# A change to a kernel

A Trainium2 kernel in Tile for eight cores. Each change is traced through the code before it is run; then its result is given, and at the end why.

## The inputs

From the reference program:

~~~python
kernel_name = 'mk_decoder_postln_d1_seqx_r4_3c2bed'
~~~

The reference program's inputs, by name, type and shape, before any split over the cores:

~~~text
x: bfloat16 [1, 2048, 256]
ctx_1024: bfloat16 [1, 1601, 256]
L0_attn_W_in: bfloat16 [256, 256]
L0_attn_b_in: bfloat16 [256]
L0_attn_log_A: bfloat16 [16, 16]
L0_attn_B_p: bfloat16 [16, 16]
L0_attn_C_p: bfloat16 [16, 16]
L0_attn_W_out: bfloat16 [256, 256]
L0_attn_b_out: bfloat16 [256]
L0_attn_gamma: bfloat16 [256]
L0_attn_beta: bfloat16 [256]
L0_xattn_Wq: bfloat16 [256, 512]
L0_xattn_Wk: bfloat16 [256, 512]
L0_xattn_Wv: bfloat16 [256, 512]
L0_xattn_Wo: bfloat16 [512, 256]
L0_xattn_bo: bfloat16 [256]
L0_ffn_router_w: bfloat16 [16, 256]
L0_ffn_gate_up_proj: bfloat16 [16, 256, 512]
L0_ffn_down_proj: bfloat16 [16, 256, 256]
L0_ffn_shared_gate_w: bfloat16 [1024, 256]
L0_ffn_shared_up_w: bfloat16 [1024, 256]
L0_ffn_shared_down_w: bfloat16 [256, 1024]
~~~

## The kernel

This version passes the check below. Parts that the changes do not touch are left out, as marked.

~~~python
import numpy as np
from concourse import mybir
import concourse.bass as bass
from concourse import masks
F32 = mybir.dt.float32
BF = mybir.dt.bfloat16
FR = mybir.dt.float32r
I32 = mybir.dt.int32
F16 = mybir.dt.float16
A = mybir.ActivationFunctionType
# ... lines 11 to 18 stand in the diff
KB = 705
def input_shard_spec():
    return {
        "x": (None, ("core_a", "core_b", "hbm"), None),
        "L0_xattn_Wk": (None, ("core_a", "core_b")),
        "L0_xattn_Wv": (None, ("core_a", "core_b")),
    }
def _table():
    p = np.arange(128)
    e = np.arange(16.0)
# ... lines 29 to 38 stand in the diff
        cols += v.shape[1]
    return np.ascontiguousarray(np.concatenate(list(t.values()), 1).astype(np.float32)), off
def kernel(tc, ins, outs):
    nc = tc.nc
    ALL = [list(range(8))]
    blob_np, off = _table()
    blob_d = nc.inline_tensor(blob_np, name="tbl_const")
    iota_d = nc.inline_tensor(np.tile(np.arange(NS), (128, 1)).astype(np.float16), name="tbl_iota")
    rt_np = np.zeros((8, 128, 9), np.float32)
    for r in range(8):
        if r:
            rt_np[r, :, r - 1] = 1.0
        rt_np[r, :, 8] = 1.0 if r % 2 == 0 else (np.arange(128) >= 63)
    rt_d = nc.inline_tensor(rt_np, name="tbl_rank")
    from contextlib import ExitStack
    es = ExitStack()
    sb = es.enter_context(tc.sbuf_pool(name="sb", bufs=1))
    wk = es.enter_context(tc.sbuf_pool(name="wk", bufs=2))
    ps = es.enter_context(tc.psum_pool(name="ps", bufs=1))
    def S(name="S"):
        return ps.tile([128, 1024], F32, name=name, tag="S", bufs=2)
    def M(dt=F32, name="M"):
        return ps.tile([128, 512 if dt == F32 else 1024], dt, name=name, tag="M", bufs=4)
    def after(inst, dep):
        tc.add_manual_dep(inst.ins, dep.ins.name, mybir.DependencyInfo(mybir.DependencyClass.Sync, mybir.DependencyReason.DATA), reason="order of loads")
    w2 = lambda n: ins[n][:, :].rearrange("(c p) d -> p c d", p=128)
    ms = es.enter_context(tc.manual_schedule())
    def order(inst, dep):
        tc.add_manual_dep(inst.ins, dep.ins.name, mybir.DependencyInfo(mybir.DependencyClass.NoSync, mybir.DependencyReason.DATA), reason="order")
    def tr(out, in_, ident):
        nc.tensor.transpose(out, in_, ident)
    x_sb = sb.tile([128, 2, 256], BF, name="x_sb")
    win = sb.tile([128, 2, 256], BF, name="win")
    ctx = sb.tile([128, CH, 256], BF, name="ctx", tag="tA")
    rt = sb.tile([128, 9], F32, name="rt")
    rmask = rt[:, 0:8]
    bin_r = sb.tile([1, 256], BF, name="bin_r")
    cols = sb.tile([128, 3, 2], BF, name="cols")
    colv = lambda n: ins[n][:, :].flatten().rearrange("(c p) -> p c", p=128)
    wkk = sb.tile([128, 2, 128], BF, name="wkk")
# ... lines 79 to 85 stand in the diff
    nc.scalar.dma_start(out=win[:], in_=w2("L0_attn_W_in"))
    nc.scalar.dma_start(out=cols[:, 0, :], in_=colv("L0_attn_log_A"))
    nc.scalar.dma_start(out=cols[:, 1, :], in_=colv("L0_attn_B_p"))
    nc.sync.dma_start(out=bin_r[:], in_=ins["L0_attn_b_in"][:].unsqueeze(0))
    pid = nc.sync.partition_id()
    nc.sync.dma_start(out=ctx[:], in_=ins["ctx_1024"][0][bass.ds((pid % 2) * KB, CH * 128)].rearrange("(j p) d -> p j d", p=128))
    nc.sync.dma_start(out=wout[:], in_=w2("L0_attn_W_out"))
    nc.sync.dma_start(out=wkk[:], in_=w2("L0_xattn_Wk"))
    nc.sync.dma_start(out=wqb[:], in_=w2("L0_xattn_Wq"))
    nc.sync.dma_start(out=wv[:], in_=w2("L0_xattn_Wv"))
    nc.sync.dma_start(out=rt[:], in_=rt_d[bass.ds(pid, 1), :, :].rearrange("o p j -> (o p) j"))
    fall = sb.tile([128, 8, 2], F32, name="fall")
    kall = sb.tile([128, 8, CH * 128], BF, name="kall")
    vall = sb.tile([128, 8, CH, 130], BF, name="vall")
    idb = sb.tile([128, 128], BF, name="idb")
    idf = sb.tile([128, 128], F32, name="idf")
    vmine = sb.tile([128, CH, 2, 65], BF, name="vmine")
    masks.make_identity(nc, idb[:])
    cc_ctx = tc.collective(replica_groups=ALL, shared_outs=[fall[:], kall[:], vall[:]], sems=3)
    cc = cc_ctx.__enter__()
# ... lines 106 to 112 stand in the diff
    ones_b = sb.tile([128, 256], BF, name="ones_b")
    nc.vector.memset(ones_b[:], 1.0)
    ones_f = sb.tile([128, 16], F32, name="ones_f")
    nc.vector.memset(ones_f[:], 1.0)
    zero_f = sb.tile([128, 1], F32, name="zero_f")
    nc.vector.memset(zero_f[:], 0.0)
    nhalf = sb.tile([128, 1], F32, name="nhalf")
    nc.vector.memset(nhalf[:], -0.5)
    mean_b = sb.tile([128, 1], BF, name="mean_b")
    nc.vector.memset(mean_b[:], 1.0 / 256)
    ones_r = sb.tile([1, 128], FR, name="ones_r")
    nc.vector.tensor_copy(ones_r[:], ones_b[0:1, 0:128])
    a = sb.tile([128, 2], F32, name="a")
    nc.scalar.activation(a[:], cols[:, 0, :], A.Exp)
    nc.vector.tensor_scalar(a[:], a[:], 1.0, None, OP.add)
    nc.vector.reciprocal(a[:], a[:])
    def warm(n):
        p = M(name="warm")
        for i in range(n):
            nc.tensor.matmul(p[:, 0:256], ones_b[:, 0:128], ones_b[:], start=True, stop=True)
    warm(8)
    xT = sb.tile([128, 2, 256], BF, name="xT")
    winT = sb.tile([128, 2, 256], BF, name="winT")
    for src, dst, eng in ((x_sb, xT, nc.vector.tensor_copy), (win, winT, nc.scalar.copy)):
# ... lines 137 to 152 left out
    inc = cc.remote_dma_broadcast_einops(fall[:], fin[:], remote_sem=sem_f, repeat="R p f -> S p R f")
# ... lines 154 to 172 left out
    nc.scalar.activation(boc[:], bout_r[:], A.Identity, bias=bmean[:])
    apw = sb.tile([128, 2, 256], F32, name="apw")
    for ec in range(2):
        nc.vector.tensor_tensor_scan(apw[:, ec, :], a[:, ec:ec + 1].to_broadcast([128, 256]), zero_f[:].to_broadcast([128, 256]), 1.0, OP.mult, OP.add)
    ctxT = sb.tile([128, 2, CH * 128], BF, name="ctxT", tag="tB")
    for k in range(2):
        p = M(BF)
        for j in range(CH):
            tr(p[:, j * 128:j * 128 + 128], ctx[:, j, k * 128:k * 128 + 128], idb[:])
        nc.scalar.copy(ctxT[:, k, :], p[:, 0:CH * 128])
    kmine = sb.tile([128, CH * 128], BF, name="kmine")
    for o_, n in ((0, 512), (512, 384)):
        p = M()
        for k in range(2):
            nc.tensor.matmul(p[:, 0:n], wkk[:, k, :], ctxT[:, k, o_:o_ + n], start=(k == 0), stop=(k == 1))
        nc.scalar.copy(kmine[:, o_:o_ + n], p[:, 0:n])
    inc = cc.remote_dma_broadcast_einops(kall[:], kmine[:], remote_sem=sem_k, repeat="R p f -> S p R f")
    cc.wait_inc(sem_k, inc, acquire=[kall[:]])
    cs = sb.tile([128, 2, 8], F32, name="cs")
    cj = sb.tile([128, 2, 8], F32, name="cj")
    carry = sb.tile([128, 2], F32, name="carry")
    for ec in range(2):
        nc.vector.tensor_tensor_scan(cs[:, ec, :], apw[:, ec, 255:256].to_broadcast([128, 8]), fall[:, :, ec], 0.0, OP.mult, OP.add)
    for ec in range(2):
# ... lines 197 to 204 stand in the diff
    for c in range(2):
        nc.gpsimd.tensor_tensor(xb[:, c, :], x_sb[:, c, :], bcast[:, 1, :], OP.add)
    nc.gpsimd.tensor_copy(wq[:], wqb[:])
    def layernorm(srcs, dsts):
        stt = wk.tile([128, 2, 6], F32, name="stt")
        mv = wk.tile([128, 2, 2], F32, name="mv")
        rs = wk.tile([128, 2], F32, name="rs")
        for c in range(2):
            nc.vector.bn_stats(stt[:, c, :], srcs[c])
            nc.vector.bn_aggr(mv[:, c, :], stt[:, c, :])
            nc.vector.tensor_scalar(rs[:, c:c + 1], mv[:, c, 1:2], EPS, None, OP.add)
            nc.gpsimd.tensor_tensor(rs[:, c:c + 1], rs[:, c:c + 1], nhalf[:], OP.pow)
        for c in range(2):
            nc.vector.tensor_scalar(dsts[c], srcs[c], mv[:, c, 0:1], rs[:, c:c + 1], OP.subtract, OP.mult)
    CS = [(c, slice(c * 128, c * 128 + 128)) for c in range(2)]
    for c, sl in CS:
        for ec in range(2):
            nc.vector.scalar_tensor_tensor(st[:, ec, sl], apw[:, ec, sl], carry[:, ec:ec + 1], sloc[:, ec, sl], OP.mult, OP.add)
    os_, ss = [], wk.tile([128, 2], F32, name="ss")
    r1s = [wk.tile([128, 256], F32, name="r1") for c in range(2)]
    for c, sl in CS:
        po = M()
        o = po[:, 0:256]
        os_.append(o)
# ... lines 229 to 231 left out
    for c, sl in CS:
# ... lines 233 to 236 left out
    for j0, nj in ((0, 4), (4, 3)):
# ... lines 238 to 243 left out
        if j0 == 0:
            nc.scalar.copy(vmine[:, 0, :, 0:64], pvw[:, 0])
            nc.scalar.mul(vmine[:, 1, :, 0:64], pvw[:, 1], rt[:, 8:9])
            nc.scalar.copy(vmine[:, 2:4, :, 0:64], pvw[:, 2:4])
        else:
            nc.scalar.copy(vmine[:, 4:7, :, 0:64], pvw[:, 0:3])
    nc.gpsimd.tensor_copy(vmine[:, 1, :, 64], rt[:, 8:9].to_broadcast([128, 2]))
    inc = cc.remote_dma_broadcast_einops(vall[:], vmine[:].rearrange("p j h d -> p j (h d)"), remote_sem=sem_v, repeat="R p j f -> S p R j f")
    cc.wait_inc(sem_v, inc, acquire=[vall[:]])
    cc_ctx.__exit__(None, None, None)
    for c, sl in CS:
        nc.vector.scalar_tensor_tensor(r1s[c][:], os_[c], ss[:, c:c + 1], bcast[:, 0, :], OP.mult, OP.mult)
        nc.vector.tensor_tensor(r1s[c][:], r1s[c][:], xb[:, c, :], OP.add)
    layernorm([r[:] for r in r1s], [x1[:, c, :] for c in range(2)])
    for c, sl in CS:
        p = M()
        for k in range(2):
            tr(p[:, k * 128:k * 128 + 128], x1[:, c, k * 128:k * 128 + 128], idf[:])
        nc.scalar.copy(x1T[:, :, sl], p[:, 0:256].rearrange("p (k t) -> p k t", k=2))
    def queries(hp):
        p = M()
        for k in range(2):
            nc.tensor.matmul(p[:, 0:256], wq[:, k, hp * 128:hp * 128 + 128], x1T[:, k, :], start=(k == 0), stop=(k == 1))
        nc.vector.tensor_scalar(qT[:, hp, :], p[:, 0:256], 0.125, None, OP.mult)
    wo = sb.tile([128, 4, 256], FR, name="wo")
# ... lines 269 to 281 stand in the diff
    for g in range(2):
        late.append((wdn[:, 8 * g:8 * g + 8], dn[8 * g:8 * g + 8].rearrange("e (k p) f -> p e k f", p=128)))
    def T(n):
        o, w = off[n]
        return blob[:, o:o + w]
    kr = {}
    def keys(hp, half):
        if half == 0:
            kr[hp] = wk.tile([128, 13 * 128], FR, name="kr")
            return nc.vector.tensor_copy(kr[hp][:, 0:896], kall[:, 2 * hp, :])
        return nc.vector.tensor_copy(kr[hp][:, 896:1664], kall[:, 2 * hp + 1, 128:896])
    gate = None
    attnT = sb.tile([128, 4, 256], FR, name="attnT")
    chunks = [(0, j) for j in range(CH)] + [(1, j) for j in range(1, CH)]
    units = [(hp, i) for hp in range(4) for i in range(13)]
    gate = keys(0, 0)
    queries(0)
    for o_, i_ in late:
        after(nc.sync.dma_start(out=o_, in_=i_), gate)
    pvs = {}
    recs = sb.tile([128, 4, 2, 2, 1], F32, name="recs")
    def finish_heads(hp):
        pv = pvs[hp]
        attn = wk.tile([128, 2, 2, 64], F32, name="attn")
# ... lines 306 to 311 left out
    def heads_T(hp, attn):
        p = M()
        for c in range(2):
            tr(p[:, c * 128:c * 128 + 128], attn[:, c, :, :].rearrange("p h d -> p (h d)"), idf[:])
        nc.vector.tensor_copy(attnT[:, hp, :], p[:, 0:256])
    def scores(u):
        s = S()
        sv = s[:].rearrange("p (h j t) -> p h j t", h=2, j=2)
        pt = wk.tile([128, 2, 2, 256], BF, name="pt", tag="pt", bufs=5)
        for i in range(2):
            hp, ci = units[u + i]
            for h in range(2):
                hs = slice(64 * h, 64 * h + 64)
                nc.tensor.matmul(sv[:, h, i, :], kr[hp][hs, ci * 128:ci * 128 + 128], qT[hs, hp, :], start=True, stop=True)
        nc.scalar.activation(pt[:], sv, A.Exp)
        return pt
    def weighted(u, pt):
        for i in range(2):
            hp, ci = units[u + i]
            if ci == 0:
                pvs[hp] = M(name="pv")
            half, j = chunks[ci]
            for c in range(2):
                for h in range(2):
                    q = (c * 2 + h) * 65
                    nc.tensor.matmul(pvs[hp][:, q:q + 65], pt[:, h, i, c * 128:c * 128 + 128], vall[:, 2 * hp + half, j, h * 65:h * 65 + 65],
                                     start=(ci == 0 and c == 0 and h == 0), stop=(ci == 12), skip_group_check=True)
            if ci == 12:
                done.append((hp, finish_heads(hp)))
# ... lines 341 to 347 stand in the diff
        if i < 16:
            src, dst, k, f0 = (sgn, sun)[i // 8], (sgT, suT)[i // 8], (i // 4) % 2, 2 * (i % 4)
            for f in range(2):
                tr(p[:, f * 128:f * 128 + 128], src[:, f0 + f, k * 128:k * 128 + 128], idb[:])
            nc.vector.tensor_copy(dst[:, k, f0 * 128:f0 * 128 + 256], p[:, 0:256])
        elif i < 24:
            k, f0 = (i // 4) % 2, 2 * (i % 4)
            for f in range(2):
                tr(p[:, f * 128:f * 128 + 128], sdn[:, k, (f0 + f) * 128:(f0 + f) * 128 + 128], idb[:])
            nc.vector.tensor_copy(sdT[:, f0:f0 + 2, k * 128:k * 128 + 128], p[:, 0:256].rearrange("p (f h) -> p f h", f=2))
        else:
            for k in range(2):
# ... lines 360 to 484 stand in the diff
            keys(hp, 1)
            for c in range(2):
                for h in range(2):
                    hs = slice(64 * h, 64 * h + 64)
                    mxs = wk.tile([128, 4], F32, name="mxs")
                    parts = []
                    for b_, (o_, n) in enumerate(((0, 896), (896, 768))):
                        s = S()
                        parts.append((s, o_, n))
                        for q in range(0, n, 512):
                            m = min(512, n - q)
                            nc.tensor.matmul(s[:, q:q + m], qT[hs, hp, c * 128:c * 128 + 128], kr[hp][hs, o_ + q:o_ + q + m], start=True, stop=True)
                        nc.vector.tensor_reduce(mxs[:, b_:b_ + 1], s[:, 0:n], AX.X, OP.max)
                    nc.vector.tensor_tensor(mxs[:, 2:3], mxs[:, 0:1], mxs[:, 1:2], OP.max)
                    nc.vector.tensor_scalar(mxs[:, 3:4], mxs[:, 2:3], -1.0, None, OP.mult)
                    for s, o_, n in parts:
                        e = wk.tile([128, 1024], BF, name="pt", tag="pt", bufs=5)
                        nc.scalar.activation(e[:, 0:n], s[:, 0:n], A.Exp, bias=mxs[:, 3:4])
                        p = M(BF)
                        for i in range(n // 128):
                            tr(p[:, i * 128:i * 128 + 128], e[:, i * 128:i * 128 + 128], idb[:])
                        eT = wk.tile([128, 1024], BF, name="pt", tag="pt", bufs=5)
                        nc.vector.tensor_copy(eT[:, 0:n], p[:, 0:n])
                        for i in range(n // 128):
                            ci = o_ // 128 + i
                            half, j = chunks[ci]
                            if ci == 0 and c == 0 and h == 0:
                                pvs[hp] = M(name="pv")
                            q = (c * 2 + h) * 65
# ... lines 514 to 637 stand in the diff
        for c in range(2):
            (nc.sync, nc.scalar)[c].dma_start(out=dst[c], in_=oall[:, c])
    es.close()
~~~

## The check

Each version is built for the chip and then run in the instruction-level simulator with its race detector on. The run must end, and the outputs must be finite and agree with the reference within bounds. A version can fail by a data race, a semaphore race, a deadlock, NaN or inf, wrong values, a read of memory that it has not written, or a refusal by the build. The simulator fills memory that was never written with NaN and refuses most reads of bytes that still belong to an earlier tile. Tile gives a tile its slot at its first write; tiles of one tag take their slots in the order in which the code first writes them, while other ready work may be reordered; a deadlock over slots is found when the kernel is built. The race detector takes semaphore waits and drains, with what follows from them, as order. Queue order serves between TensorE's matmuls and transposes, except in the row-tile case below; on another engine it does not order a compute instruction's write after an earlier compute instruction's read, whatever the distance. It also counts as data races, when nothing orders them, two engines on one PSUM bank and 32-partition quadrant, reads included; two matmuls from different row tiles of one tiling mode into one bank and quadrant; and two Pool instructions in which different Q7 cores both read or both write the same 16 partitions, the cores being counted from each operand's start partition. A wait on an engine's compute instruction covers its earlier compute instructions. Most reads of SBUF or PSUM bytes last written under another tensor's name are refused, padding included.

## Change 1, to the kernel above

~~~diff
--- before.py
+++ after.py
@@ -11,8 +11,8 @@
 OP = mybir.AluOpType
 AX = mybir.AxisListType
 EPS = 1e-5
-W = 64
-NX = 3
+W = 32
+NX = 7
 NW = 16 + NX
 NS = NW * W
 CH = 7
@@ -29,10 +29,11 @@
     t = {}
     t["U"] = (p[:, None] < p[None, :]).astype(np.float32)
     t["pri"] = np.tile(16.0 - e, (128, 2))
-    t["thr"] = np.tile(np.repeat(W * np.arange(1, 4), 16), (128, 1))
-    t["eid"] = np.tile(e - 15.0, (128, 1))
-    t["jid"] = np.tile(np.repeat(np.arange(3.0), 16), (128, 1))
-    t["sid"] = p[:, None] + 128.0 * np.arange(10)[None, :]
+    t["thr"] = np.tile(np.repeat(W * np.arange(1, NX + 1), 16), (128, 1))
+    j = np.arange(NX)[:, None]
+    t["jid"] = np.tile((j + 15 - e[None, :15]).reshape(-1), (128, 1))
+    t["jwt"] = np.tile(np.broadcast_to(16.0 ** (j % 4), (NX, 15)).reshape(-1), (128, 1))
+    t["sid"] = p[:, None] + 128.0 * np.arange(6)[None, :]
     off, cols = {}, 0
     for n, v in t.items():
         off[n] = (cols, v.shape[1])
@@ -79,7 +80,7 @@
     wv = sb.tile([128, 2, 128], BF, name="wv")
     wout = sb.tile([128, 2, 256], BF, name="wout")
     bout_r = sb.tile([1, 256], BF, name="bout_r")
-    bcast = sb.tile([128, 3, 256], BF, name="bcast")
+    bcast = sb.tile([128, 2, 256], BF, name="bcast")
     wqb = sb.tile([128, 2, 512], BF, name="wqb")
     wob = sb.tile([128, 4, 256], BF, name="wob")
     nc.scalar.dma_start(out=x_sb[:], in_=ins["x"][0].rearrange("(c p) d -> p c d", p=128))
@@ -106,7 +107,7 @@
     sem_f, sem_k, sem_v = cc.sems
     nc.gpsimd.dma_start(out=cols[:, 2, :], in_=colv("L0_attn_C_p"))
     nc.gpsimd.dma_start(out=bout_r[:], in_=ins["L0_attn_b_out"][:].unsqueeze(0))
-    for i, n in ((1, "L0_attn_beta"), (0, "L0_attn_gamma"), (2, "L0_xattn_bo")):
+    for i, n in ((1, "L0_attn_beta"), (0, "L0_attn_gamma")):
         nc.gpsimd.dma_start(out=bcast[:, i, :], in_=ins[n][:].partition_broadcast(128))
     nc.gpsimd.memset(vmine[:, :, :, 64:65], 1.0)
     nc.gpsimd.tensor_copy(idf[:], idb[:])
@@ -197,8 +198,7 @@
         nc.vector.scalar_tensor_tensor(cj[:, ec, :], cs[:, ec, :], 1.0, rmask, OP.mult, OP.mult, accum_out=carry[:, ec:ec + 1])
     st = sb.tile([128, 2, 256], FR, name="st")
     x1 = sb.tile([128, 2, 256], F32, name="x1")
-    x1b = sb.tile([128, 2, 256], F32, name="x1b")
-    x1T = sb.tile([128, 2, 256], FR, name="x1T", tag="tD")
+    x1T = sb.tile([128, 2, 256], FR, name="x1T")
     qT = sb.tile([128, 4, 256], FR, name="qT")
     xb = sb.tile([128, 2, 256], F32, name="xb", tag="tE")
     wq = sb.tile([128, 2, 512], FR, name="wq", tag="tC")
@@ -269,13 +269,19 @@
     blob = sb.tile([128, blob_np.shape[1]], F32, name="blob")
     iota = sb.tile([128, NS], F16, name="iota")
     rw = sb.tile([16, 256], BF, name="rw")
+    bo_b = sb.tile([1, 256], BF, name="bo_b")
+    bo_r = sb.tile([1, 256], FR, name="bo_r")
+    idr = sb.tile([128, 128], FR, name="idr")
+    onr = sb.tile([128, 128], FR, name="onr")
+    neg_f = sb.tile([128, 16], F32, name="neg_f")
+    einv = sb.tile([128, 2], F32, name="einv")
     sgn = sb.tile([128, 8, 256], BF, name="sgn", tag="sgn")
     sun = sb.tile([128, 8, 256], BF, name="sun")
     sdn = sb.tile([128, 2, 1024], BF, name="sdn")
     wgu = sb.tile([128, 16, 2, 512], BF, name="wgu")
     wdn = sb.tile([128, 16, 2, 256], BF, name="wdn")
     gu, dn = ins["L0_ffn_gate_up_proj"], ins["L0_ffn_down_proj"]
-    late = [(wob[:], w2("L0_xattn_Wo")), (rw[:], ins["L0_ffn_router_w"][:, :]), (sgn[:], w2("L0_ffn_shared_gate_w")), (sun[:], w2("L0_ffn_shared_up_w")),
+    late = [(bo_b[:], ins["L0_xattn_bo"][:].unsqueeze(0)), (wob[:], w2("L0_xattn_Wo")), (rw[:], ins["L0_ffn_router_w"][:, :]), (sgn[:], w2("L0_ffn_shared_gate_w")), (sun[:], w2("L0_ffn_shared_up_w")),
             (sdn[:], w2("L0_ffn_shared_down_w")), (blob[:], blob_d[:, :]), (iota[:], iota_d[:, :])]
     for g in range(4):
         late.append((wgu[:, 4 * g:4 * g + 4], gu[4 * g:4 * g + 4].rearrange("e (k p) f -> p e k f", p=128)))
@@ -341,7 +347,7 @@
     sgT = sb.tile([128, 2, 1024], BF, name="sgT")
     suT = sb.tile([128, 2, 1024], BF, name="suT")
     sdT = sb.tile([128, 8, 256], BF, name="sdT")
-    rwT = sb.tile([128, 2, 16], F32, name="rwT")
+    rwT = sb.tile([128, 2, 16], FR, name="rwT")
     u_b = sb.tile([128, 128], BF, name="u_b")
     def prep(i):
         p = M(BF)
@@ -360,125 +366,94 @@
                 tr(p[:, k * 16:k * 16 + 16], rw[:, k * 128:k * 128 + 128], idb[0:16, 0:16])
             nc.vector.tensor_copy(rwT[:].rearrange("p a b -> p (a b)"), p[:, 0:32])
             nc.gpsimd.tensor_copy(u_b[:], T("U"))
-    done = []
-    waiting = [scores(0), scores(2)]
-    keys(0, 1)
-    pieces = iter(range(25))
-    for u in range(0, 52, 2):
-        ready = list(done)
-        done.clear()
-        if u < 48:
-            waiting.append(scores(u + 4))
-        weighted(u, waiting.pop(0))
-        for hp_, at in ready:
-            heads_T(hp_, at)
-        hp, ci = units[u]
-        if u in (2, 4, 6):
-            queries(u // 2)
-        if hp < 3 and ci in (4, 5):
-            keys(hp + 1, 0)
-        if hp < 3 and ci in (6, 7):
-            keys(hp + 1, 1)
-        if u == 6:
-            nc.gpsimd.tensor_copy(wo[:], wob[:])
-            for c in range(2):
-                nc.gpsimd.tensor_tensor(x1b[:, c, :], x1[:, c, :], bcast[:, 2, :], OP.add)
-        if u >= 8 and not ready:
-            for _ in range(2 if u >= 22 and u % 4 == 0 else 1):
-                i = next(pieces, None)
-                if i is not None:
-                    prep(i)
-    for i in pieces:
-        prep(i)
-    for hp_, at in done:
-        heads_T(hp_, at)
     x2 = sb.tile([128, 2, 256], F32, name="x2", tag="tE")
     x2b = sb.tile([128, 2, 256], BF, name="x2b")
-    x2Tf = sb.tile([128, 2, 256], F32, name="x2Tf", tag="tD")
+    x2r = sb.tile([128, 2, 256], FR, name="x2r")
     x2T = sb.tile([128, 2, 256], BF, name="x2T")
-    pl = M(name="pl")
-    mm = lambda o, l, r, s0, s1: nc.tensor.matmul(o, l, r, start=s0, stop=s1, skip_group_check=True)
-    pout = M(name="pout")
     hsh = sb.tile([128, 8, 256], BF, name="hsh", tag="sgn")
     mx = sb.tile([128, 2, 1], F32, name="mx")
     eq = sb.tile([128, 2, 16], F32, name="eq")
     vm = sb.tile([128, 2, 1], F32, name="vm")
     oh = sb.tile([128, 2, 16], BF, name="oh")
     sc = sb.tile([128, 2, 1], F32, name="sc")
-    pc = M(name="pc")
-    g3 = sb.tile([128, 3, 16], F32, name="g3")
-    nx = sb.tile([128, 16], F32, name="nx")
-    cum = sb.tile([128, 16], F32, name="cum")
-    d1 = sb.tile([128, 16], F32, name="d1")
-    pr = sb.tile([128, 2, 16], F32, name="pr")
-    pd = sb.tile([128, 2, 16], F32, name="pd")
-    sm = sb.tile([128, 6, 2], F32, name="sm")
-    perm = sb.tile([128, 2, NS], BF, name="perm", tag="tA")
-    slot = sm[:, 5, :]
-    def to_slots():
-        r1s = [wk.tile([128, 256], F32, name="r1") for c in range(2)]
+    pl = None
+    mm = lambda o, l, r, s0, s1: nc.tensor.matmul(o, l, r, start=s0, stop=s1, skip_group_check=True)
+    okr = sb.tile([128, 16], F32, name="okr")
+    okc = sb.tile([128, 1], F32, name="okc")
+    unsafe = sb.tile([1, 1], I32, name="unsafe")
+    rfl = recs[:].rearrange("p a b c o -> p (a b c o)")
+    def residual(po):
         for c, sl in CS:
-            po = M()
-            for hp in range(4):
-                nc.tensor.matmul(po[:, 0:256], attnT[:, hp, sl], wo[:, hp, :], start=(hp == 0), stop=(hp == 3))
-            nc.vector.tensor_tensor(r1s[c][:], po[:, 0:256], x1b[:, c, :], OP.add)
-        layernorm([r[:] for r in r1s], [x2[:, c, :] for c in range(2)])
+            mm(po[:, c * 256:c * 256 + 256], ones_r[:], bo_r[:], c == 0, False)
+            for k in range(2):
+                mm(po[:, c * 256 + k * 128:c * 256 + k * 128 + 128], x1T[:, k, sl], idr[:], False, False)
+    def project(po, hp, cs=(0, 1)):
+        for c in cs:
+            mm(po[:, c * 256:c * 256 + 256], attnT[:, hp, c * 128:c * 128 + 128], wo[:, hp, :], False, hp == 3)
+    def shared(i, on_pool=True):
+        s = S()
+        for w_, b in ((sgT, 0), (suT, 512)):
+            for f in range(2):
+                for k in range(2):
+                    mm(s[:, b + f * 256:b + f * 256 + 256], w_[:, k, (2 * i + f) * 128:(2 * i + f) * 128 + 128], x2T[:, k, :], k == 0, k == 1)
+        sg = wk.tile([128, 512], BF, name="sg", tag="pt", bufs=5)
+        nc.scalar.activation(sg[:], s[:, 0:512], A.Silu)
+        dst = hsh[:, 2 * i:2 * i + 2, :].rearrange("p a b -> p (a b)")
+        if on_pool:
+            up = wk.tile([128, 512], BF, name="up", tag="pt", bufs=5)
+            nc.scalar.copy(up[:], s[:, 512:1024])
+            nc.gpsimd.tensor_tensor(dst, sg[:], up[:], OP.mult)
+        else:
+            nc.vector.tensor_tensor(dst, sg[:], s[:, 512:1024], OP.mult)
+    def to_experts(po, check):
+        nonlocal pl
+        pos = [po[:, c * 256:c * 256 + 256] for c in range(2)]
+        stt = wk.tile([128, 2, 6], F32, name="stt")
+        mv = wk.tile([128, 2, 2], F32, name="mv")
+        rs = wk.tile([128, 2], F32, name="rs")
+        for c in range(2):
+            nc.vector.bn_stats(stt[:, c, :], pos[c])
+            nc.vector.bn_aggr(mv[:, c, :], stt[:, c, :])
+            nc.vector.tensor_scalar(rs[:, c:c + 1], mv[:, c, 1:2], EPS, None, OP.add)
+            nc.gpsimd.tensor_tensor(rs[:, c:c + 1], rs[:, c:c + 1], nhalf[:], OP.pow)
+        if check:
+            nc.vector.tensor_scalar(okr[:], rfl, 1e-25, None, OP.is_ge)
+            nc.vector.scalar_tensor_tensor(okr[:], rfl, 1e25, okr[:], OP.is_le, OP.mult, accum_out=okc[:])
+        for c in range(2):
+            nc.vector.tensor_scalar(x2[:, c, :], pos[c], mv[:, c, 0:1], rs[:, c:c + 1], OP.subtract, OP.mult)
+        warm(14)
+        if pl is None:
+            pl = M(name="pl")
         for c, sl in CS:
             p = M()
             for k in range(2):
                 tr(p[:, k * 128:k * 128 + 128], x2[:, c, k * 128:k * 128 + 128], idf[:])
             pk = p[:, 0:256].rearrange("p (k t) -> p k t", k=2)
-            nc.vector.tensor_copy(x2Tf[:, :, sl], pk)
-            nc.scalar.copy(x2T[:, :, sl], x2Tf[:, :, sl])
+            nc.vector.tensor_copy(x2r[:, :, sl], pk)
+            nc.scalar.copy(x2T[:, :, sl], pk)
             nc.gpsimd.tensor_copy(x2b[:, c, :], x2[:, c, :])
-            for k in range(2):
-                nc.tensor.matmul(pl[:, c * 16:c * 16 + 16], x2Tf[:, k, sl], rwT[:, k, :], start=(k == 0), stop=(k == 1))
-        def shared(i):
-            s = S()
-            for w_, b in ((sgT, 0), (suT, 512)):
-                for f in range(2):
-                    for k in range(2):
-                        nc.tensor.matmul(s[:, b + f * 256:b + f * 256 + 256], w_[:, k, (2 * i + f) * 128:(2 * i + f) * 128 + 128], x2T[:, k, :], start=(k == 0), stop=(k == 1))
-            sg = wk.tile([128, 512], BF, name="sg", tag="pt", bufs=5)
-            up = wk.tile([128, 512], BF, name="up", tag="pt", bufs=5)
-            nc.scalar.activation(sg[:], s[:, 0:512], A.Silu)
-            nc.scalar.copy(up[:], s[:, 512:1024])
-            nc.gpsimd.tensor_tensor(hsh[:, 2 * i:2 * i + 2, :].rearrange("p a b -> p (a b)"), sg[:], up[:], OP.mult)
+        for c, sl in CS:
+            for k in range(2):
+                mm(pl[:, c * 16:c * 16 + 16], x2r[:, k, sl], rwT[:, k, :], c == 0 and k == 0, k == 1)
+        if check:
+            mm(pl[0:1, 96:97], okc[:], ones_f[:, 0:1], False, True)
+            nc.vector.tensor_scalar(unsafe[:], pl[0:1, 96:97], 2047.5, None, OP.is_lt)
         pri = T("pri").rearrange("p (c e) -> p c e", c=2)
         plv = pl[:, 0:32].rearrange("p (c e) -> p c e", c=2)
         b16 = lambda ap: ap.to_broadcast([128, 2, 16])
         nc.vector.tensor_reduce(mx[:, :, 0], plv, AX.X, OP.max)
+        nc.gpsimd.tensor_tensor(sc[:, :, 0], einv[:], mx[:, :, 0], OP.pow)
         nc.vector.tensor_tensor(eq[:], plv, b16(mx[:]), OP.is_equal)
         nc.vector.tensor_tensor(eq[:], eq[:], pri, OP.mult)
         nc.vector.tensor_reduce(vm[:, :, 0], eq[:], AX.X, OP.max)
         nc.vector.tensor_tensor(oh[:], pri, b16(vm[:]), OP.is_equal)
-        nc.scalar.activation(sc[:], mx[:], A.Tanh, scale=0.5)
         shared(0)
         ob1 = ones_b[:, 0:128]
-        mm(pc[:, 0:16], ob1, oh[:, 0, :], True, False)
-        mm(pc[:, 0:16], ob1, oh[:, 1, :], False, True)
-        mm(pc[:, 16:32], u_b[:], oh[:, 0, :], False, True)
-        mm(pc[:, 32:48], ob1, oh[:, 0, :], False, False)
-        mm(pc[:, 32:48], u_b[:], oh[:, 1, :], False, True)
-        shared(1)
-        nc.vector.tensor_tensor(g3[:], pc[:, 0:16].unsqueeze(1).to_broadcast([128, 3, 16]), T("thr").rearrange("p (k e) -> p k e", k=3), OP.is_gt)
-        nc.vector.tensor_reduce(nx[:], g3[:].rearrange("p k e -> p e k"), AX.X, OP.add)
-        nc.vector.tensor_tensor_scan(cum[:], ones_f[:], nx[:], 0.0, OP.mult, OP.add)
-        nc.vector.tensor_tensor(d1[:], cum[:], nx[:], OP.subtract)
-        nc.vector.tensor_tensor(d1[:], d1[:], T("eid"), OP.subtract)
-        nc.vector.tensor_tensor(pd[:], d1[:].unsqueeze(1).to_broadcast([128, 2, 16]), oh[:], OP.mult)
-        nc.vector.tensor_reduce(sm[:, 1, :], pd[:], AX.X, OP.add)
-        nc.vector.tensor_tensor(pr[:], pc[:, 16:48].rearrange("p (c e) -> p c e", c=2), oh[:], OP.mult)
-        nc.vector.tensor_reduce(sm[:, 0, :], pr[:], AX.X, OP.add)
-        nc.vector.tensor_scalar(sm[:, 2, :], vm[:, :, 0], -float(W), 16.0 * W, OP.mult, OP.add)
-        nc.vector.scalar_tensor_tensor(sm[:, 3, :], sm[:, 0, :], float(W), sm[:, 1, :], OP.is_ge, OP.mult)
-        nc.vector.tensor_tensor(sm[:, 4, :], sm[:, 0, :], sm[:, 2, :], OP.add)
-        nc.vector.scalar_tensor_tensor(sm[:, 5, :], sm[:, 3, :], float(W), sm[:, 4, :], OP.mult, OP.add)
-        nc.vector.tensor_scalar(sc[:], sc[:], 0.5, 0.5, OP.mult, OP.add)
-        for c in range(2):
-            nc.vector.tensor_scalar(perm[:, c, :], iota[:], slot[:, c:c + 1], sc[:, c, :], OP.is_equal, OP.mult)
-        shared(2)
-        shared(3)
+        mm(pl[:, 32:48], ob1, oh[:, 0, :], False, False)
+        mm(pl[:, 32:48], ob1, oh[:, 1, :], False, True)
+        mm(pl[:, 48:64], u_b[:], oh[:, 0, :], False, True)
+        mm(pl[:, 64:80], ob1, oh[:, 0, :], False, False)
+        mm(pl[:, 64:80], u_b[:], oh[:, 1, :], False, True)
     def row_max_attention():
         for hp in range(4):
             keys(hp, 0)
@@ -514,124 +489,237 @@
                             nc.tensor.matmul(pvs[hp][:, q:q + 65], eT[:, i * 128:i * 128 + 128], vall[:, 2 * hp + half, j, h * 65:h * 65 + 65],
                                              start=(ci == 0 and c == 0 and h == 0), stop=(ci == 12), skip_group_check=True)
             heads_T(hp, finish_heads(hp))
-    to_slots()
-    okr = sb.tile([128, 16], F32, name="okr")
-    okc = sb.tile([128, 1], F32, name="okc")
-    unsafe = sb.tile([1, 1], I32, name="unsafe")
-    rfl = recs[:].rearrange("p a b c o -> p (a b c o)")
-    nc.vector.tensor_scalar(okr[:], rfl, 1e-25, None, OP.is_ge)
-    nc.vector.scalar_tensor_tensor(okr[:], rfl, 1e25, okr[:], OP.is_le, OP.mult, accum_out=okc[:])
-    pf = M(name="pf")
-    nc.tensor.matmul(pf[0:1, 0:1], okc[:], ones_f[:, 0:1], start=True, stop=True)
-    nc.vector.tensor_scalar(unsafe[:], pf[0:1, 0:1], 2047.5, None, OP.is_lt)
+    done = []
+    waiting = [scores(0), scores(2)]
+    keys(0, 1)
+    pieces = iter(range(25))
+    po = None
+    for u in range(0, 52, 2):
+        ready = list(done)
+        done.clear()
+        if u < 48:
+            waiting.append(scores(u + 4))
+        weighted(u, waiting.pop(0))
+        for hp_, at in ready:
+            heads_T(hp_, at)
+        hp, ci = units[u]
+        if u in (2, 4, 6):
+            queries(u // 2)
+        if hp < 3 and ci in (4, 5):
+            keys(hp + 1, 0)
+        if hp < 3 and ci in (6, 7):
+            keys(hp + 1, 1)
+        if u == 6:
+            nc.gpsimd.tensor_copy(wo[:], wob[:])
+            nc.gpsimd.tensor_copy(bo_r[:], bo_b[:])
+            nc.gpsimd.tensor_copy(idr[:], idb[:])
+            nc.gpsimd.tensor_copy(onr[:], ones_b[:, 0:128])
+            nc.gpsimd.memset(neg_f[:], -1.0)
+            nc.gpsimd.memset(einv[:], float(np.exp(-1.0)))
+        if u >= 8 and not ready:
+            for _ in range(2 if u >= 22 and u % 4 == 0 else 1):
+                i = next(pieces, None)
+                if i is not None:
+                    prep(i)
+        if u == 46:
+            for i in pieces:
+                prep(i)
+            po = M(name="po")
+            residual(po)
+        if u == 48:
+            for hp_ in range(3):
+                project(po, hp_)
+    nc.scalar.activation(okc[:], zero_f[:], A.Silu)
+    (hp_, at), = done
+    p = M()
+    for c in range(2):
+        tr(p[:, c * 128:c * 128 + 128], at[:, c, :, :].rearrange("p h d -> p (h d)"), idf[:])
+        nc.vector.tensor_copy(attnT[:, 3, c * 128:c * 128 + 128], p[:, c * 128:c * 128 + 128])
+    project(po, 3)
+    to_experts(po, True)
     flag = nc.values_load(unsafe[0:1, 0:1], min_val=0, max_val=1)
     with tc.If(flag != 0, preferred_fallthrough_block=False):
         row_max_attention()
-        to_slots()
-    xe = sb.tile([1, 3, 16], F32, name="xe")
-    xs = sb.tile([1, 4], F32, name="xs")
-    xi = sb.tile([1, 4], I32, name="xi")
-    nc.vector.tensor_tensor(xe[:], cum[0:1, :].unsqueeze(1).to_broadcast([1, 3, 16]), T("jid")[0:1].rearrange("p (k e) -> p k e", k=3), OP.is_le)
-    nc.vector.tensor_reduce(xs[:, 0:3], xe[:], AX.X, OP.add)
-    nc.vector.tensor_scalar(xi[:, 0:3], xs[:, 0:3], 15.0, None, OP.min)
-    vflat = vall[:].rearrange("p a b c -> p (a b c)")
-    wgx = vflat[:, 0:3072].rearrange("p (j k f) -> p j k f", j=NX, k=2)
-    wdx = vflat[:, 3072:4608].rearrange("p (j k f) -> p j k f", j=NX, k=2)
-    ys = vflat[:, 4608:7168].rearrange("p (q f) -> p q f", q=10)
-    evs = [nc.sync.value_load(xi[0:1, j:j + 1], min_val=0, max_val=15) for j in range(NX)]
-    for j in range(NX):
-        nc.sync.dma_start(out=wgx[:, j], in_=gu[bass.ds(evs[j], 1)].rearrange("o (k p) f -> p (o k) f", p=128))
-    for j in range(NX):
-        nc.sync.dma_start(out=wdx[:, j], in_=dn[bass.ds(evs[j], 1)].rearrange("o (k p) f -> p (o k) f", p=128))
+        po2 = M(name="po")
+        residual(po2)
+        for hp_ in range(4):
+            project(po2, hp_)
+        to_experts(po2, False)
+    g3 = sb.tile([128, NX, 16], F32, name="g3")
+    nx = sb.tile([128, 16], F32, name="nx")
+    cum = sb.tile([128, 16], F32, name="cum")
+    d1 = sb.tile([128, 16], F32, name="d1")
+    pr = sb.tile([128, 2, 16], F32, name="pr")
+    pd = sb.tile([128, 2, 16], F32, name="pd")
+    sm = sb.tile([128, 8, 2], F32, name="sm")
+    perm = sb.tile([128, 2, NS], BF, name="perm", tag="tA")
+    permT = sb.tile([128, 6, 256], BF, name="permT", tag="tB")
+    slotm, slot = sm[:, 4, :], sm[:, 7, :]
+    SM = 16 * W
+    SX = NX * W
+    V = nc.vector
+    V.tensor_scalar(sm[:, 2, :], vm[:, :, 0], -float(W), 16.0 * W, OP.mult, OP.add)
+    V.tensor_scalar(sc[:], sc[:], 1.0, None, OP.add)
+    V.tensor_tensor(pr[:], pl[:, 48:80].rearrange("p (c e) -> p c e", c=2), oh[:], OP.mult)
+    V.reciprocal(sc[:], sc[:])
+    V.tensor_reduce(sm[:, 0, :], pr[:], AX.X, OP.add)
+    V.tensor_tensor(g3[:], pl[:, 32:48].unsqueeze(1).to_broadcast([128, NX, 16]), T("thr").rearrange("p (k e) -> p k e", k=NX), OP.is_gt)
+    V.tensor_scalar(sm[:, 1, :], sm[:, 0, :], float(W), 4096.0, OP.is_ge, OP.mult)
+    V.tensor_tensor(sm[:, 3, :], sm[:, 0, :], sm[:, 2, :], OP.add)
+    V.tensor_reduce(nx[:], g3[:].rearrange("p k e -> p e k"), AX.X, OP.add)
+    V.tensor_tensor(slotm, sm[:, 3, :], sm[:, 1, :], OP.add)
+    V.tensor_tensor_scan(cum[:], neg_f[:], nx[:], 16.0, OP.add, OP.add)
+    for h in range(2):
+        for c in range(2):
+            V.tensor_scalar(perm[:, c, h * 256:h * 256 + 256], iota[:, h * 256:h * 256 + 256], slotm[:, c:c + 1], sc[:, c, :], OP.is_equal, OP.mult)
+    V.tensor_tensor(d1[:], cum[:], nx[:], OP.subtract)
+    xe = sb.tile([1, NX, 15], F32, name="xe")
+    xs = sb.tile([1, 2], F32, name="xs")
+    xi = sb.tile([1, 2], I32, name="xi")
+    jid = T("jid")[0:1].rearrange("p (k e) -> p k e", k=NX)
+    jwt = T("jwt")[0:1].rearrange("p (k e) -> p k e", k=NX)
+    V.tensor_tensor(xe[:], cum[0:1, 0:15].unsqueeze(1).to_broadcast([1, NX, 15]), jid, OP.is_le)
+    V.tensor_tensor(pd[:], d1[:].unsqueeze(1).to_broadcast([128, 2, 16]), oh[:], OP.mult)
+    for i, (a_, b_) in enumerate(((0, 4), (4, NX))):
+        V.scalar_tensor_tensor(xe[:, a_:b_], xe[:, a_:b_], 1.0, jwt[:, a_:b_], OP.mult, OP.mult, accum_out=xs[:, i:i + 1])
+    V.tensor_reduce(sm[:, 5, :], pd[:], AX.X, OP.add)
+    V.tensor_copy(xi[:], xs[:])
+    V.scalar_tensor_tensor(sm[:, 6, :], sm[:, 0, :], float(W), sm[:, 5, :], OP.is_ge, OP.mult)
+    V.scalar_tensor_tensor(slot, sm[:, 6, :], float(W), sm[:, 3, :], OP.mult, OP.add)
+    for c in range(2):
+        V.tensor_scalar(perm[:, c, SM:NS], iota[:, SM:NS], slot[:, c:c + 1], sc[:, c, :], OP.is_equal, OP.mult)
     dg = sb.tile([128, 2, 128], FR, name="dg")
-    onr = sb.tile([128, 128], FR, name="onr")
-    nc.gpsimd.tensor_copy(onr[:], ones_b[:, 0:128])
+    for c in range(2):
+        V.tensor_scalar(dg[:, c, :], idf[:], slot[:, c:c + 1], None, OP.mult)
     srow = sb.tile([128, 256], F16, name="srow")
-    p = M()
-    for c in range(2):
-        nc.gpsimd.tensor_scalar(dg[:, c, :], idf[:], slot[:, c:c + 1], None, OP.mult)
-        nc.tensor.matmul(p[:, c * 128:c * 128 + 128], onr[:], dg[:, c, :], start=True, stop=True)
-    nc.scalar.copy(srow[:], p[:, 0:256])
-    permT = sb.tile([128, 10, 256], BF, name="permT", tag="tB")
     kflat = kall[:].rearrange("p a b -> p (a b)")
-    xsT = kflat[:, 0:2 * NS].rearrange("p (k s) -> p k s", k=2)
-    hT = kflat[:, 2 * NS:4 * NS].rearrange("p (k s) -> p k s", k=2)
-    gw = lambda w, k, f: (wgu[:, w] if w < 16 else wgx[:, w - 16])[:, k, f * 128:f * 128 + 128]
-    dw = lambda w, k: (wdn[:, w] if w < 16 else wdx[:, w - 16])[:, k, :]
-    span = lambda g: (list(range(4 * g, min(4 * g + 4, NW))), 4 * g * W, (min(4 * g + 4, NW) - 4 * g) * W)
-    def gather(g):
-        ws, o_, n = span(g)
+    kview = lambda o, n: kflat[:, o:o + 2 * n].rearrange("p (k s) -> p k s", k=2)
+    xsT, hT, xsX = kview(0, SM), kview(2 * SM, SM), kview(4 * SM, SX)
+    hTX = kview(4 * SM + 2 * SX, 1024)
+    nc.gpsimd.memset(hTX, 0.0)
+    ys = vall[:].rearrange("p a b c -> p (a b c)")[:, 0:6 * 256].rearrange("p (q f) -> p q f", q=6)
+    pout = None
+    def gather(dst, o_, n, eng):
         p = M()
         for k in range(2):
             for c in range(2):
-                nc.tensor.matmul(p[:, k * 256:k * 256 + n], x2b[:, c, k * 128:k * 128 + 128], perm[:, c, o_:o_ + n], start=(c == 0), stop=(c == 1))
-        nc.scalar.copy(xsT[:, :, o_:o_ + n], p[:].rearrange("p (k s) -> p k s", k=2)[:, :, 0:n])
+                mm(p[:, k * 256:k * 256 + n], x2b[:, c, k * 128:k * 128 + 128], perm[:, c, o_:o_ + n], c == 0, c == 1)
+        eng(dst, p[:].rearrange("p (k s) -> p k s", k=2)[:, :, 0:n])
     def gate_up(g):
-        ws, o_, n = span(g)
         s = S()
-        for i, w in enumerate(ws):
+        for i in range(8):
+            w = 8 * g + i
             for f in range(4):
                 q = f * 256 + i * W
                 for k in range(2):
-                    nc.tensor.matmul(s[:, q:q + W], gw(w, k, f), xsT[:, k, w * W:w * W + W], start=(k == 0), stop=(k == 1), skip_group_check=True)
+                    mm(s[:, q:q + W], wgu[:, w, k, f * 128:f * 128 + 128], xsT[:, k, w * W:w * W + W], k == 0, k == 1)
         sv = s[:].rearrange("p (f s) -> p f s", f=4)
         sg = wk.tile([128, 2, 256], BF, name="sg2", tag="pt", bufs=5)
-        nc.scalar.activation(sg[:, :, 0:n], sv[:, 0:2, 0:n], A.Silu)
-        nc.vector.tensor_tensor(hT[:, :, o_:o_ + n], sg[:, :, 0:n], sv[:, 2:4, 0:n], OP.mult)
+        nc.scalar.activation(sg[:], sv[:, 0:2], A.Silu)
+        V.tensor_tensor(hT[:, :, g * 256:g * 256 + 256], sg[:], sv[:, 2:4], OP.mult)
     def down(g):
-        ws, o_, n = span(g)
-        p = M()
-        for i, w in enumerate(ws):
-            b = (i % 2) * 64
-            for k in range(2):
-                nc.tensor.matmul(p[b:b + 64, (i // 2) * 256:(i // 2) * 256 + 256], hT[:, k, w * W:w * W + W], dw(w, k), start=(k == 0), stop=(k == 1), skip_group_check=True)
-        if len(ws) == 4:
-            nc.vector.tensor_copy(ys[:, 2 * g:2 * g + 2, :], p[:].rearrange("p (q h) -> p q h", q=2))
-        else:
-            nc.vector.tensor_copy(ys[:, 8, :], p[:, 0:256])
-            nc.vector.tensor_copy(ys[0:64, 9, :], p[0:64, 256:512])
-    def scatter(g):
-        for q in (2 * g, 2 * g + 1):
-            m = 128 if q < 9 else 64
-            for c in range(2):
-                mm(pout[:, c * 256:c * 256 + 256], permT[0:m, q, c * 128:c * 128 + 128], ys[0:m, q, :], False, q == 9)
-    def permute_back(qs):
-        for q in qs:
-            nc.vector.tensor_scalar(permT[:, q, :], srow[:], T("sid")[:, q:q + 1], None, OP.is_equal)
-    gather(0)
-    gather(1)
+        p = M()
+        for b in range(2):
+            for k in range(2):
+                for i in range(4):
+                    w = 8 * g + 4 * b + i
+                    mm(p[32 * i:32 * i + 32, b * 256:b * 256 + 256], hT[:, k, w * W:w * W + W], wdn[:, w, k, :], k == 0, k == 1)
+                yield
+        (nc.scalar.copy, V.tensor_copy)[g](ys[:, 2 * g:2 * g + 2, :], p[:].rearrange("p (q h) -> p q h", q=2))
+    XG = ((0, 1, 2, 3), (4, 5, 6))
+    def gate_up_x():
+        s = S()
+        for j in range(NX):
+            for f in range(4):
+                q = f * 256 + j * W
+                for k in range(2):
+                    mm(s[:, q:q + W], wgu[:, bass.ds(ex[j], 1), k, f * 128:f * 128 + 128].rearrange("p o f -> p (o f)"), xsX[:, k, j * W:j * W + W], k == 0, k == 1)
+                    yield
+        sv = s[:].rearrange("p (f s) -> p f s", f=4)
+        sg = wk.tile([128, 2, 256], BF, name="sg2", tag="pt", bufs=5)
+        nc.scalar.activation(sg[:, :, 0:SX], sv[:, 0:2, 0:SX], A.Silu)
+        for g in range(2):
+            n = len(XG[g])
+            o_ = lambda ap: ap[:, :, g * 128:g * 128 + n * W].rearrange("p k (j s) -> p k j s", j=n)
+            for k in range(2):
+                V.tensor_tensor(diag(k, g, n), o_(sg[:])[:, k], o_(sv[:, 2:4])[:, k], OP.mult)
+    def diag(k, g, n):
+        o = 4 * SM + 2 * SX + k * 1024 + g * 512
+        return kflat[:, o:o + n * 160].rearrange("p (j s) -> p j s", j=n)[:, :, 0:W]
+    def down_x():
+        p = M()
+        for g in range(2):
+            for i, j in enumerate(XG[g]):
+                for k in range(2):
+                    mm(p[:, g * 256:g * 256 + 256], hTX[:, k, j * 128:j * 128 + 128], wdn[:, bass.ds(ex[j], 1), k, :].rearrange("p o f -> p (o f)"), g == 0 and i == 0 and k == 0, i == len(XG[g]) - 1 and k == 1)
+                    yield
+        V.tensor_copy(ys[:, 4, :], p[:, 0:256])
+        nc.scalar.copy(ys[:, 5, :], p[:, 256:512])
+    def scatter(qs, last=False):
+        for c in range(2):
+            for q in qs:
+                m = 128
+                mm(pout[:, c * 256:c * 256 + 256], permT[0:m, q, c * 128:c * 128 + 128], ys[0:m, q, :], False, last and q == 5)
+                yield
+    def shared_down(fs):
+        for c in range(2):
+            for f in fs:
+                mm(pout[:, c * 256:c * 256 + 256], hsh[:, f, c * 128:c * 128 + 128], sdT[:, f, :], False, False)
+                yield
+    def shared_one(f):
+        p = M()
+        for w_, b in ((sgT, 0), (suT, 256)):
+            for k in range(2):
+                mm(p[:, b:b + 256], w_[:, k, f * 128:f * 128 + 128], x2T[:, k, :], k == 0, k == 1)
+                yield
+        sg = wk.tile([128, 256], BF, name="sg1", tag="pt", bufs=5)
+        nc.scalar.activation(sg[:], p[:, 0:256], A.Silu)
+        V.tensor_tensor(hsh[:, f, :], sg[:], p[:, 256:512], OP.mult)
+    def pout_start():
+        nonlocal pout
+        pout = M(name="pout")
+        for c, sl in CS:
+            for k in range(2):
+                mm(pout[:, c * 256 + k * 128:c * 256 + k * 128 + 128], x2r[:, k, sl], idr[:], c == 0 and k == 0, False)
+                yield
+    def slot_rows():
+        p = M()
+        for c in range(2):
+            mm(p[:, c * 128:c * 128 + 128], onr[:], dg[:, c, :], True, True)
+            yield
+        nc.scalar.copy(srow[:], p[:, 0:256])
+        for q in range(6):
+            V.tensor_scalar(permT[:, q, :], srow[:], T("sid")[:, q:q + 1], None, OP.is_equal)
+    def merge(slow, fast, n):
+        fast = iter(fast)
+        for _ in slow:
+            for _ in range(n):
+                next(fast, None)
+        for _ in fast:
+            pass
+    def chain(*gs):
+        for g in gs:
+            yield from g
+    shared(1)
+    warm(4)
+    gather(xsT[:, :, 0:256], 0, 256, nc.scalar.copy)
+    gather(xsT[:, :, 256:512], 256, 256, nc.scalar.copy)
     gate_up(0)
-    permute_back((0, 1, 2, 3))
-    for c in range(2):
-        for f in range(8):
-            mm(pout[:, c * 256:c * 256 + 256], hsh[:, f, c * 128:c * 128 + 128], sdT[:, f, :], c == 0 and f == 0, False)
-    gather(2)
+    gather(xsX, SM, SX, nc.scalar.copy)
+    ex = []
+    for i, n in ((0, 4), (1, NX - 4)):
+        v = nc.tensor.value_load(xi[0:1, i:i + 1], min_val=0, max_val=16 ** n - 1)
+        ex += [(v >> (4 * j)) & 15 for j in range(n)]
     gate_up(1)
-    permute_back((4, 5, 6))
-    down(0)
-    gather(3)
-    gate_up(2)
-    permute_back((7, 8, 9))
-    down(1)
-    gather(4)
-    scatter(0)
-    gate_up(3)
-    down(2)
-    scatter(1)
-    gate_up(4)
-    down(3)
-    scatter(2)
-    down(4)
-    scatter(3)
-    scatter(4)
+    merge(chain(shared_one(4), shared_one(5), down(0), shared_one(6), shared_one(7), down(1), pout_start(), slot_rows(), shared_down(range(0, 4))), gate_up_x(), 1)
+    merge(chain(scatter((0, 1, 2, 3)), shared_down(range(4, 8))), down_x(), 1)
+    for _ in scatter((4, 5), True):
+        pass
     ob = sb.tile([128, 2, 256], BF, name="ob")
     oall = sb.tile([128, 2, 8, 256], BF, name="oall", tag="tC")
     dst = outs[0][0].rearrange("(r c p) d -> c p r d", c=2, p=128)
     with tc.collective(replica_groups=ALL, shared_outs=[oall[:]], sems=2) as cc:
-        r1s = [wk.tile([128, 256], F32, name="r1") for c in range(2)]
-        for c in range(2):
-            nc.vector.tensor_tensor(r1s[c][:], pout[:, c * 256:c * 256 + 256], x2[:, c, :], OP.add)
-        layernorm([r[:] for r in r1s], [ob[:, c, :] for c in range(2)])
+        layernorm([pout[:, c * 256:c * 256 + 256] for c in range(2)], [ob[:, c, :] for c in range(2)])
         for c in range(2):
             inc = cc.remote_dma_broadcast_einops(oall[:, c], ob[:, c, :], remote_sem=cc.sems[c], repeat="R p f -> S p R f")
             cc.wait_inc(cc.sems[c], inc, acquire=[oall[:, c]])
~~~

### Trace

1. Hunks in order.
 - W=32, NX=7: NW=23, NS=736, and the slot indices change.
 - Tables: `thr` is 112 wide, `jid`/`jwt` 105 each, `sid` 6; `eid` goes.
 - `bcast` shrinks to two rows; `L0_xattn_bo` moves to `bo_b`/`bo_r`.
 - `x1T` leaves tag tD; `x1b` goes.
 - New tiles are `idr`, `onr`, `neg_f`, `einv`, `x2r`; `rwT` becomes FR.
 - The attention loop moves below the helpers, and `po` (tag M) accumulates residual and projection.
 - `to_experts` keeps logits, safety count and expert counts in one bank `pl`.
 - Extra experts are read in place through TensorE registers, `wgx`/`wdx` go, and `hTX` becomes a block-diagonal area inside `kall`.
 - `pout` starts with x2, and generators interleave the tail.

2. Are seven extra windows enough? An expert with n tokens needs floor((n-1)/32) extras. Over 256 tokens the sum is at most floor(255/32)=7, which fits NX=7. `thr` is 32..224 with `is_gt`: n=256 gives 7, n=32 gives 0.

3. Scan: state = (state - 1) + nx, from 16. So cum_e = 15 - e + C_e, with C inclusive, and `d1 = cum - nx` is 15 - e + exclusive count, the old `eid` form. The slot for rank r≥32 is r + 32e + 32(15-e+excl) = 512 + (r-32) + 32·excl. The first extra lands at 512 and the last below 736. Main slots use `slotm`, where r≥32 adds 4096, beyond any iota entry under 512. F16 holds integers to 2048 exactly.

4. Expert ids: `cum[0:1, 0:15] <= j+15-e` is C_e ≤ j. Counting e=0..14 gives at most 15, so the old min is built in. Weights 16^(j%4) give at most 65535 for j=0..3 and 4095 for j=4..6, exact in fp32 and equal to the declared `max_val`. `(v >> (4 * j)) & 15` yields 0..15, inside `wgu`'s 16. Whether the builder derives that bound from shift and mask is not shown. It is the main unknown for a refusal.

5. `residual`: the first matmul has start only at c=0. The Trainium skill's PSUM page says `first_mm` clears the bits of the whole bank over the written quadrants. M=128, so all four are cleared. At c=1 the bias matmul with start False finds clear bits and overwrites; the two identity matmuls then add x1. Is the K=1 bias beside K=128 a row-tile conflict? Both c use the same K=1 tile, and a K=128 matmul belongs to another tiling mode, so the listed race does not apply. `ones_r` and `bo_r` are FR on one partition; `bo_r` is written at u==6 from `bo_b`, first in `late`.

6. Projection: at u=48 hp 0..2 are read. hp2 ends in `weighted(38)` and `heads_T` runs at u=40, so `attnT[:, 2]` exists. hp3 ends in `weighted(50)`; `done` was cleared at that trip's start, so the one-element unpack holds. Tag M at u=46 holds `pv` of hp3 and `po`, leaving two slots for temporaries.

7. `pl`: logits start at c=0,k=0. `pl[0:1, 96:97]` with start False is the first write to its column after that start, so it finds clear bits and overwrites. Columns 32..47 and 64..79 each overwrite then add; 48..63 gets one write. Could VectorE's reads of `plv` meet these PE writes? It is one tile and one bank, and Tile serialises any same-bank pair of engines. The count matmuls also need `oh`, which follows those reads. In the branch a second start clears the bits again. `pl` is first written before the If, so it is not a tile of the branch.

8. Two engines read one bank in `nc.vector.tensor_copy(x2r..., pk)` with `nc.scalar.copy(x2T..., pk)`, and in `down_x`'s two evacuations. A read-read pair collides per the PSUM page, but each pair is within one tile, so the same bank tracking orders it.

9. Gate: `einv` pow mx is exp(-mx); plus 1 and reciprocal give the sigmoid. `einv` is set on Pool at u==6, `mx` is SBUF, so Pool touches no PSUM. Router logits now use FR operands. The Trainium skill does not say how much FR rounds; x2 already carries bf16 probabilities, keys and values, so near ties were exposed before.

10. `down(g)`: i=0..3 write `p[32i:32i+32]`, column tiles 0/32/64/96, K=128 each, so one row tile. For b=0 the k=0 starts clear quadrant i only, then k=1 adds. The b=1 starts clear again after b=0 is complete. `ys[:, 2g+b]` row 32i+s is slot 256g+128b+32i+s, agreeing with `sid`.

11. `hTX` begins at 4·512+2·224=2496 and ends at 4544, under 8·896=7168. `diag` puts window i of a group at i·160 = i·128+32i. For g=0 that is 0,160,320,480, the last ending at 512. For k=1,g=1 the start is 4032 and the view ends at 4512. `memset(hTX, 0.0)` precedes in code, so every column `down_x` reads is written, under `kall`'s own name. Window j's product lands on rows 32i, zeros elsewhere; rows 96..127 of `ys[:, 5]` are written zeros. `down_x` starts once, and g=1 columns find clear bits.

12. Does the memset or `xsT` overwrite `kall` while keys still read it? `keys` and `row_max_attention` come earlier in code and Tile tracks that tile. The same goes for `vall` under `ys`.

13. Interleave: the slow chain yields 4+4+2+4+4+2+4+2+8=34 times and `gate_up_x` has 56 steps; the rest drain after. Only `gate_up_x` holds an S slot there. M holds `pout` and one temporary. `pout` first starts in `pout_start`, before `shared_down`. hsh rows 0..3 come from `shared(0)`, `shared(1)`, and 4..7 from `shared_one`, all before `shared_down(range(4, 8))`. `pout` is released only after later M tiles are written, but tag M has four slots and the temporaries use the others, so no slot cycle.

14. hsh shares tag sgn: all `prep` pieces are issued by u=46, before `shared(0)`. `x1T`, `bo_r`, `idr` and `attnT` survive into the branch. Space: `x1b` (2 KiB) leaves and `perm`, `permT`, `iota`, `bcast` shrink, roughly paying for `x2r`, `idr`, `bo_r`.

15. `okc` is written by the Silu warm-up, then by the accumulator output. The order is tracked, and the later value is what the count uses.

16. Weighing: indices, written bits, banks and slots all close on printed lines. The riskiest new access is the TensorE register-indexed read of `wgu`/`wdn`, closed by `& 15` and the 16 entries of those tiles. A builder refusal of that expression ranks first among remaining risks, then FR routing differences. The forecast is a pass.

Verdict before the run: it passes the check (chance of passing: 72 in 100).

### Result

The version passed the check.

## Why change 1 passed

A near version read memory that it had not written, or went out of bounds:

~~~text
concourse.bass_interp.WorkerFailure: Worker process crashed during simulation: 1 (exit code 1), 2 (exit code 1), 3 (exit code 1), 4 (exit code 1), 5 (exit code 1), 6 (exit code 1), 7 (exit code 1), 8 (exit code 1)
Worker 1 raised RuntimeError: Attempt to read data for psum tensor pl_1007 (id: 84) accessed memory that's potentially conflicting with
- warm_992 (line 62, id: 83)
(The other workers' errors are in this exception's `raised`, and on stderr.)
~~~

From that version to this one:

~~~diff
--- before.py
+++ after.py
@@ -433,10 +433,9 @@
             nc.scalar.copy(x2T[:, :, sl], pk)
             nc.gpsimd.tensor_copy(x2b[:, c, :], x2[:, c, :])
+        for c, sl in CS:
+            for k in range(2):
+                mm(pl[:, c * 16:c * 16 + 16], x2r[:, k, sl], rwT[:, k, :], c == 0 and k == 0, k == 1)
         if check:
-            mm(pl[0:1, 96:97], okc[:], ones_f[:, 0:1], True, True)
-        for c, sl in CS:
-            for k in range(2):
-                mm(pl[:, c * 16:c * 16 + 16], x2r[:, k, sl], rwT[:, k, :], not check and c == 0 and k == 0, k == 1)
-        if check:
+            mm(pl[0:1, 96:97], okc[:], ones_f[:, 0:1], False, True)
             nc.vector.tensor_scalar(unsafe[:], pl[0:1, 96:97], 2047.5, None, OP.is_lt)
         pri = T("pri").rearrange("p (c e) -> p c e", c=2)
~~~

The place where it could most easily have broken is the shared bank `pl`, whose slot had just held `warm(14)`. Those matmuls write `p[:, 0:256]` on all 128 partitions, so their written bits are set in all four quadrants. The PSUM page of the Trainium skill gives the deciding rule: a starting matmul clears bits over the whole 2 KiB bank, but only in the 32-partition quadrants that it writes, and a matmul without start adds wherever the bit is set.

In the near version the first write was `pl[0:1, 96:97]` with start True. Its one output row cleared quadrant 0 only. The logits then had start False because of `not check`, so on partitions 32 to 127 they would add to warm-up sums. The message names `pl` reading memory that conflicts with `warm`. It prints no instruction, but the logits are the first access of `pl` after the one-row write, every other read of `pl` finds `pl`'s own writes or comes after them, and the repair changes only that order and those start flags.

Here the logits go first with `c == 0 and k == 0`. That output spans 128 partitions and clears all four quadrants. Every later group, the count at column 96 included, uses start False on its own columns, finds clear bits and overwrites. By the skill's rule the near version would silently add stale sums on the chip (not run).

The trace in hindsight. The forecast was right. Step 7 decided it: logits start at c=0,k=0 and column 96 then overwrites. It leaned on step 5 for the quadrant rule and did not ask what a one-row start would leave set, so the sharpest risk was closed without being named. Step 1 is false in calling `onr` a new tile: the diff moves it up from the code after the branch. Step 13 is false in its count: "4+4+2+4+4+2+4+2+8=34 times". Each `down` yields once per `b` and `k`, 4 times, so the sum is 4+4+4+4+4+4+4+2+8=38; 18 of the 56 `gate_up_x` steps drain afterwards. The pass settles, for build and simulator, the shift-and-mask register index of step 4, the K=1 matmul of step 5 and the FR logits of step 9 on these inputs. The space sum in step 14 was an estimate, which the build settles.

To carry over. When several matmul groups share a reused PSUM bank, check that the first one issued has start and writes every 32-partition quadrant that later start-False groups touch; a one-row start clears one quadrant only.
